# A change to a kernel

A Trainium2 kernel in raw Bass. Each change is traced through the code before it is run; then its result is given, and at the end why.

## The inputs

From the reference program:

~~~python
kernel_name = 'mk_hybrid_d1_jaxref_r4_d22c1f'
~~~

The reference program's inputs, by name, type and shape:

~~~text
L0_attn_a_x: float32 [4, 2048, 256]
L0_attn_a_W_q: float32 [256, 256]
L0_attn_a_W_k: float32 [256, 256]
L0_attn_a_W_v: float32 [256, 256]
L0_attn_a_W_o: float32 [256, 256]
L0_attn_a_b_o: float32 [256]
L0_attn_b_time_decay: float32 [256]
L0_attn_b_time_mix_k: float32 [256]
L0_attn_b_time_mix_v: float32 [256]
L0_attn_b_time_mix_r: float32 [256]
L0_attn_b_Wk: float32 [256, 256]
L0_attn_b_Wv: float32 [256, 256]
L0_attn_b_Wr: float32 [256, 256]
L0_attn_b_Wo: float32 [256, 256]
L0_ffn_W_exp: float32 [256, 1024]
L0_ffn_b_exp: float32 [1024]
L0_ffn_up_weights: float32 [10, 512, 2, 2]
L0_ffn_up_bias: float32 [1024]
L0_ffn_down_weights: float32 [10, 512, 2, 2]
L0_ffn_W_con: float32 [1024, 256]
L0_ffn_b_con: float32 [256]
L0_ffn_down_bias: float32 [256]
~~~

## The kernel

This version passes the check below. Parts that the changes do not touch are left out, as marked.

~~~python
from contextlib import ExitStack
import concourse.bass as bass
from concourse import mybir
F32 = mybir.dt.float32
BF16 = mybir.dt.bfloat16
F32R = mybir.dt.float32r
ALU = mybir.AluOpType
ACT = mybir.ActivationFunctionType
AX = mybir.AxisListType
P = 128
BATCH, SEQ, D = 4, 2048, 256
HEADS, HD = 16, 16
HID = 1024
STAGES = 10
CT = D // P
HT = HID // P
BLK = 512
TT = BLK // P
BPS = SEQ // BLK
NBLK = BATCH * BPS
EPS = 1e-5
GH = 4
HG = HEADS // GH
UNITS = BATCH * HG
KB = SEQ // P
GROUPS = SEQ // BLK
# ... lines 27 to 37 left out
class Steps:
    LEAD = 46
    RING = 3
# ... lines 41 to 47 left out
        self.first = {}
# ... lines 49 to 104 left out
    def add(self, kind, step, what):
        self.plan.setdefault(kind, []).append((step, what))
    def due(self, kind, step, u, before=True, after=True):
# ... lines 108 to 113 left out
    def peak_due(self, step, u, after=True):
# ... lines 115 to 121 left out
    def freed(self, u, z, s, par):
        i = self.banks * z + 2 * s + par
        at = i - self.RING + 1
        if i < self.RING:
            back = self.lap + i - self.RING
# ... lines 127 to 131 left out
def wait(eng, sem, value):
    if isinstance(value, int) and value <= 0:
        return
    eng.wait_ge(sem, value)
def apart(eng):
    eng.nop(nofuse=True)
# ... lines 138 to 141 left out
def consts_phase(nc, k, w):
    with ExitStack() as ctx:
        sb = lambda n, s, d=F32: ctx.enter_context(nc.sbuf_tensor(n, s, d))
        ps = lambda n, s, d=F32: ctx.enter_context(nc.psum_tensor(n, s, d))
        sem = lambda n: ctx.enter_context(nc.semaphore(n))
# ... lines 147 to 158 left out
        scaled = sb("scaled", [P, HT, D + 1])
# ... lines 160 to 170 left out
        small_loaded = sem("c_small_loaded")
# ... lines 172 to 195 left out
        block = ctx.enter_context(nc.Block())
        PAIRS = HT // 2
# ... lines 198 to 203 left out
        def _(sp):
            for n in range(LOW):
                if n >= 2:
                    sp.wait_ge(spread, n - 1)
                sp.dma_start(row[:, n % 2], w.up_weights[n].rearrange("(o k) r c -> o (k r c)", o=1))\
                    .then_inc(row_loaded[n % 2], 16)
            for i, m in enumerate((w.b_o, w.b_con, w.down_bias)):
                sp.dma_start(rows[:, i], m.rearrange("(o n) -> o n", o=1)).then_inc(rows_loaded, 16)
            sp.dma_start(k.w_o[:], w.W_o.rearrange("(t p) n -> p t n", p=P)).then_inc(small_loaded, 16)
            for i, m in enumerate((w.time_decay, w.time_mix_v, w.time_mix_r)):
                sp.dma_start(k.channel[:, i, :], m.rearrange("(t p) -> p t", p=P),
                             allow_slow_non_contiguous=True).then_inc(small_loaded, 16)
            sp.dma_start(up_bias[:], w.up_bias.rearrange("(t p) -> p t", p=P),
                         allow_slow_non_contiguous=True).then_inc(small_loaded, 16)
            sp.wait_ge(small_loaded, 5 * 16)
            for t in range(4):
                sp.wait_ge(down_copied, t + 1)
                sp.dma_start(k.down_dram[:, 2 * t:2 * t + 2], down_matrix[:, 2 * t:2 * t + 2]).then_inc(matrix_stored, 16)
            for c in range(CT):
                sp.wait_ge(matrix_copied, c + 1)
# ... lines 224 to 226 left out
        def _(pool):
# ... lines 228 to 240 left out
            pool.tensor_tensor(rows[:, 1], rows[:, 1], rows[:, 2], ALU.add).then_inc(rows_added, 1)
# ... lines 242 to 246 left out
        def _(dve):
            count = [0]
            def high_stages(which, x, stages, base):
                for m, stage in enumerate(stages):
                    src, dst = x[m % 2], x[(m + 1) % 2]
                    for n in range(PAIRS):
                        a, b = pair(stage, n)
                        for r, out in enumerate((a, b)):
# ... lines 255 to 257 left out
                            dve.scalar_tensor_tensor(
                                dst[:, out, 0:wide], src[:, b, 0:wide],
                                high_w[:, which, stage - LOW, n, rc:rc + 1], scaled[:, 2 * n + r, 0:wide],
                                ALU.mult, ALU.add).then_inc(high_done, 1)
                    dve.wait_ge(high_done, base + (m + 1) * PAIRS * 2)
            def low_stages(which, out):
                for t in range(HT):
# ... lines 265 to 267 left out
                for m in range(LOW):
# ... lines 269 to 282 left out
                    for c in range(2):
                        part = weights[:, :, c] if which == 0 else weights[:, c]
                        half = v[:, c].unsqueeze(1).broadcast_to(shape)
# ... lines 286 to 289 left out
                    dve.tensor_tensor(o, product[:, 0].rearrange("p (r b s) -> p r b s", r=2, s=s),
                                      product[:, 1].rearrange("p (r b s) -> p r b s", r=2, s=s),
                                      ALU.add).then_inc(low_stage, 1)
                    dve.wait_ge(low_stage, which * LOW + m + 1)
            dve.wait_ge(ident_step, 2)
            low_stages(0, low_up)
            high_stages(1, down_x, range(STAGES - 1, LOW - 1, -1), 0)
            low_stages(1, low_down)
            dve.wait_ge(small_loaded, 5 * 16)
            high_stages(0, up_x, range(LOW, STAGES), HIGH_OPS)
            dve.tensor_tensor(k.hidden_bias[:], up_x[HIGH % 2][:, :, D], up_bias[:], ALU.add).then_inc(bias_ready, 1)
            dve.wait_ge(bias_ready, 1)
        @block.scalar
        def _(act):
# ... lines 304 to 321 left out
            for m, stage in enumerate(range(STAGES - 1, LOW - 1, -1)):
                if m:
                    act.wait_ge(high_done, m * PAIRS * 2)
                for n in range(PAIRS):
                    a, _ = pair(stage, n)
                    for r in range(2):
                        act.activation(scaled[:, 2 * n + r, 0:D], down_x[m % 2][:, a, 0:D], ACT.Copy,
                                       scale=high_w[:, 1, stage - LOW, n, r:r + 1]).then_inc(high_scaled, 1)
            for t in range(2):
                act.wait_ge(turned, t + 1)
                act.activation(exp_cols[:, 4 * t:4 * t + 4, 0:D],
                               bank[:, 2 * t:2 * t + 2, :].rearrange("p b (t n) -> p (b t) n", n=D),
                               ACT.Copy).then_inc(exp_copied, 1)
            for i, dst in enumerate((k.w_r, wo_t)):
                act.wait_ge(turned, 3)
                act.activation(dst[:], bank[:, 4 + i].rearrange("p (a n) -> p a n", a=CT), ACT.Copy)\
                    .then_inc(square_copied, 1)
            act.wait_ge(composed, 1)
            act.activation(k.w_vo[:], bank[:, 6].rearrange("p (a n) -> p a n", a=CT), ACT.Copy).then_inc(vo_copied, 1)
            act.wait_ge(small_loaded, 5 * 16)
            act.activation(k.channel[:, 3, :], k.channel[:, 0, :], ACT.Exp).then_inc(k.setup_done, 1)
            act.wait_ge(k.setup_done, 1)
            act.activation(k.channel[:, 4, :], k.channel[:, 3, :], ACT.Exp, scale=-1.0).then_inc(k.setup_done, 1)
            for t in range(HT):
                act.wait_ge(applied, t + 1)
                act.activation(up_x[0][:, t], bank[:, t, 0:D + 1], ACT.Copy).then_inc(up_copied, 1)
            for m, stage in enumerate(range(LOW, STAGES)):
                act.wait_ge(up_copied, HT)
# ... lines 350 to 353 left out
                for n in range(PAIRS):
                    a, _ = pair(stage, n)
                    for r in range(2):
                        act.activation(scaled[:, 2 * n + r], up_x[m % 2][:, a], ACT.Copy,
                                       scale=high_w[:, 0, stage - LOW, n, 2 * r:2 * r + 1]).then_inc(high_scaled, 1)
            for t in range(4):
                act.wait_ge(down_applied, t + 1)
                act.activation(down_matrix[:, 2 * t:2 * t + 2], bank[:, t].rearrange("p (t n) -> p t n", n=D),
                               ACT.Copy).then_inc(down_copied, 1)
            for c in range(CT):
                act.wait_ge(up_turned, c + 1)
                act.activation(up_matrix[:, c], bank[:, 4 + 2 * c:6 + 2 * c].rearrange("p b n -> p (b n)"),
                               ACT.Copy).then_inc(matrix_copied, 1)
# ... lines 367 to 369 left out
        def _(pe):
            pe.wait_ge(ident_step, 2)
            pe.wait_ge(exp_loaded, 2 * 16)
            for t in range(HT):
# ... lines 374 to 399 left out
            pe.wait_ge(up_copied, HT)
# ... lines 401 to 411 left out
def project_phase(nc, k, w):
    with ExitStack() as ctx:
        sb = lambda n, s, d=F32: ctx.enter_context(nc.sbuf_tensor(n, s, d))
        sem = lambda n: ctx.enter_context(nc.semaphore(n))
# ... lines 416 to 418 left out
        x_in = sb("a_x", [P, 2, TT, D])
# ... lines 420 to 426 left out
        p_turn = ctx.enter_context(nc.psum_tensor("a_turn", [P, CT, BLK], F32))
        p_qk = ctx.enter_context(nc.psum_tensor("a_qk", [P, 2 * CT, BLK], F32))
        p_v = ctx.enter_context(nc.psum_tensor("a_v", [P, TT, D], F32))
        x_loaded = [sem(f"a_x_loaded{i}") for i in range(2)]
        stat_step = sem("a_stat_step")
        stats_done = sem("a_stats_done")
        eps_added = sem("a_eps_added")
        rstd_done = sem("a_rstd_done")
        xn_done = sem("a_xn_done")
# ... lines 436 to 445 left out
        stored = [sem(f"a_stored{i}") for i in range(2)]
        block = ctx.enter_context(nc.Block())
        x_tiles = w.x.rearrange("b (n j p) c -> (b n) p j c", n=BPS, p=P)
        def sequences(eng, body):
            for j in range(BPS):
                body(0, j)
            with eng.Fori(1, BATCH - 1) as b:
                for j in range(BPS):
                    body(b, j)
            for j in range(BPS):
                body(BATCH - 1, j)
# ... lines 457 to 459 left out
        def _(sp):
# ... lines 461 to 463 left out
            def store(b, j):
                t = b * BPS + j
                z = j % 2
                wait(sp, part1, 4 * t + 4)
                apart(sp)
                wait(sp, part2, 4 * t + 4)
                apart(sp)
                for m in range(2 * CT):
                    dst = k.q_parts if m < CT else k.k_parts
                    sp.dma_start(dst[b * CT + m % CT, :, :, j * BLK:(j + 1) * BLK].rearrange("i r s -> r i s"),
                                 part[:, z, :, m, :].bitcast(F32)).then_inc(stored[z], 16)
            def load(b, j):
                t = b * BPS + j
                wait(sp, xn_done, TT * (t - 1))
                apart(sp)
                sp.dma_start(x_in[:, j % 2], x_tiles[t]).then_inc(x_loaded[j % 2], 16)
            load(0, 0)
            load(0, 1)
            def body(b, j):
                if not (isinstance(b, int) and b == BATCH - 1 and j >= BPS - 2):
                    load(b, j + 2) if j + 2 < BPS else load(b + 1, j + 2 - BPS)
                if not (isinstance(b, int) and (b, j) == (0, 0)):
                    if j:
                        store(b, j - 1)
                    else:
                        store(b - 1, BPS - 1)
# ... lines 490 to 494 left out
        def _(pool):
            def inverse_std(b, j):
                t = b * BPS + j
                z = j % 2
                wait(pool, stats_done, TT * (t + 1))
                apart(pool)
                pool.tensor_scalar(var_eps[:, z], mean_var[:, z, :, 1], EPS, None, ALU.add).then_inc(eps_added, 1)
                wait(pool, eps_added, t + 1)
                pool.tensor_tensor(rstd[:, z], var_eps[:, z], k.minus_half[:], ALU.pow).then_inc(rstd_done, 1)
            inverse_std(0, 0)
            inverse_std(0, 1)
            def body(b, j):
                if not (isinstance(b, int) and b == BATCH - 1 and j >= BPS - 2):
                    inverse_std(b, j + 2) if j + 2 < BPS else inverse_std(b + 1, j + 2 - BPS)
            sequences(pool, body)
        @block.vector
        def _(dve):
            def statistics(b, j):
                t = b * BPS + j
                z = j % 2
                wait(dve, x_loaded[z], 16 * (b * (BPS // 2) + j // 2 + 1))
                for a in range(TT):
                    dve.bn_stats(stats[:, z, a], x_in[:, z, a]).then_inc(stat_step, 1)
                wait(dve, stat_step, TT * (t + 1))
                wait(dve, rstd_done, t - 1)
                apart(dve)
                for a in range(TT):
                    dve.bn_aggr(mean_var[:, z, a], stats[:, z, a]).then_inc(stats_done, 1)
            def norm(b, j):
                t = b * BPS + j
                z = j % 2
                wait(dve, stats_done, TT * (t + 1))
                wait(dve, rstd_done, t + 1)
                wait(dve, turned, t - 1)
                for a in range(TT):
                    dve.tensor_scalar(xn[:, z, a], x_in[:, z, a], mean_var[:, z, a, 0:1], rstd[:, z, a:a + 1],
                                      ALU.subtract, ALU.mult).then_inc(xn_done, 1)
# ... lines 532 to 540 left out
            def low_half_of_turned(b, j):
                t = b * BPS + j
                for c in range(CT):
                    wait(dve, xt_done, CT * t + c + 1)
                    dve.tensor_tensor(xt[1][:, j % 2, c], p_turn[:, c], xt[0][:, j % 2, c], ALU.subtract)\
                        .then_inc(xt_low, 1)
# ... lines 547 to 553 left out
            def body(b, j):
# ... lines 555 to 567 left out
        def _(act):
# ... lines 569 to 575 left out
            def body(b, j):
# ... lines 577 to 631 left out
def attention_phase(nc, k):
    with ExitStack() as ctx:
        sb = lambda n, s, d=F32: ctx.enter_context(nc.sbuf_tensor(n, s, d))
        ps = lambda n, s, d=F32: ctx.enter_context(nc.psum_tensor(n, s, d))
        sem = lambda n: ctx.enter_context(nc.semaphore(n))
# ... lines 637 to 695 left out
        def _(sp):
            def load(u, z, i):
                dst, src, p = [(t, s, parts) for t, s, parts in ((q_op, k.q_parts, Q_PART), (k_op, k.k_parts, K_PART))][i % 2]
                i, par = i // 4, i // 2 % 2
                sp.dma_start(dst[z][par * HALF + i * HD:par * HALF + (i + 1) * HD, :, :].bitcast(F32),
                             src[u // 2, p[i], z * HALF:(z + 1) * HALF]
                             .rearrange("(p a r) s -> a r p s", p=2, a=2)[par]).then_inc(loaded[z], 16)
# ... lines 703 to 710 left out
            def step(u, z, s, before, after):
# ... lines 712 to 746 left out
        def _(pool):
# ... lines 748 to 779 left out
            def step(u, z, s, before, after):
# ... lines 781 to 805 left out
        def _(dve):
# ... lines 807 to 823 left out
            def step(u, z, s, before, after):
# ... lines 825 to 847 left out
        def _(act):
            def step(u, z, s, before, after):
# ... lines 850 to 867 left out
        def _(pe):
# ... lines 869 to 922 left out
            def values_product(v, y, g, kind, kb, first, rounds, masked):
# ... lines 924 to 936 left out
                for h in range(GH):
                    if kind in ("full", "diag"):
                        last = product(h, kb, 0, slot[h // 2], 0, BLK, kb == 0, False)
                    elif kind == "wedge":
# ... lines 941 to 947 left out
            def step(u, z, s, before, after):
# ... lines 949 to 958 left out
                    peak_bank(v, y, j, 0).then_inc(peak_ready, 1)
# ... lines 960 to 988 stand in the diff
        x_t = [sb(f"x_t{i}", [P, CT, BLK], F32R) for i in range(2)]
        hidden = [sb(f"hidden{i}", [P, HT, BLK], F32R) for i in range(2)]
# ... lines 991 to 995 left out
        p_turn = ps("turn", [P, CT, BLK])
        p_h = ps("h", [P, 2, BLK])
# ... lines 998 to 1006 stand in the diff
        h_ready = sem("h_ready")
# ... lines 1008 to 1011 left out
        w_ready = sem("w_ready")
        w_read = sem("w_read")
# ... lines 1014 to 1061 stand in the diff
            return k.x_all[:, bass.ds(t, 1)].rearrange("p u a n -> p (u a) n")
        pieces = []
        for i in range(4):
            h = i % 2
            raw = k.x_all[:, NBLK // 2 + i].rearrange("p a n -> p (a n)")
            if i < 2:
                pieces.append((k.up_dram[:, h], raw, *[x[:, h] for x in k.up_half]))
            else:
                four = slice(h * HT // 2, (h + 1) * HT // 2)
                pieces.append((k.down_dram[:, four], raw.rearrange("p (t n) -> p t n", n=D),
# ... lines 1072 to 1078 stand in the diff
                    for i, (dram, raw, _, _) in enumerate(pieces):
                        sp.dma_start(raw, dram).then_inc(weights_loaded[i], 16)
                wait(sp, w_read, t - 1)
                apart(sp)
                sp.dma_start(x_in[:, z], x_tiles[t]).then_inc(x_loaded[z], 16)
                wait(sp, low_a, t - 1)
                apart(sp)
                wait(sp, scaled, t)
                apart(sp)
                for g in range(HG):
                    rows = slice((g % 2) * HALF, (g % 2 + 1) * HALF)
                    sp.dma_start(num[rows, z, g // 2], k.ctx[b * HG + g, j].rearrange("(h v r) s -> v h r s", h=GH, v=2)[0])\
                        .then_inc(side_loaded[z], 16)
# ... lines 1092 to 1109 stand in the diff
                wait(pool, stats_done[i], TT * (t + 1))
                apart(pool)
                pool.tensor_scalar(var_eps[:, i], mean_var[:, i, :, 1], EPS, None, ALU.add).then_inc(eps_added[i], 1)
                wait(pool, eps_added[i], t + 1)
                pool.tensor_tensor(rstd[:, i], var_eps[:, i], k.minus_half[:], ALU.pow).then_inc(rstd_done[i], 1)
            def normalise(b, j):
                t = b * BPS + j
                z = j % 2
# ... lines 1118 to 1145 stand in the diff
            def statistics(i, x, t):
                for a in range(TT):
                    dve.bn_stats(stats[:, i, a], x[:, a]).then_inc(stat_step[i], 1)
                wait(dve, stat_step[i], TT * (t + 1))
                wait(dve, rstd_done[i], t)
                apart(dve)
                for a in range(TT):
                    dve.bn_aggr(mean_var[:, i, a], stats[:, i, a]).then_inc(stats_done[i], 1)
            def norm(i, x, out, t, out_free, out_value):
                wait(dve, stats_done[i], TT * (t + 1))
                wait(dve, rstd_done[i], t + 1)
                wait(dve, out_free, out_value)
                for a in range(TT):
                    ins = dve.tensor_scalar(out[:, a], x[:, a], mean_var[:, i, a, 0:1], rstd[:, i, a:a + 1],
                                            ALU.subtract, ALU.mult)
                ins.then_inc(xn_done[i], 1)
# ... lines 1162 to 1168 stand in the diff
                        dve.tensor_copy(state[:, :, 0:1], state[:, :, BLK:BLK + 1]).then_inc(carried, 1)
# ... lines 1170 to 1186 stand in the diff
                    ins.then_inc(mixed, 1)
            def low_half_of_matrices():
                for i, (_, raw, high, low) in enumerate(pieces):
                    wait(dve, weights_high, i + 1)
                    dve.tensor_tensor(low, raw, high, ALU.subtract).then_inc(weights_low, 1)
            def low_half_of_context(b, j):
                t = b * BPS + j
                wait(dve, copied_a, t + 1)
                wait(dve, w_ready, t)
# ... lines 1196 to 1213 stand in the diff
                if first:
                    wait(dve, biased, t + 1)
                    for a in range(2):
# ... lines 1217 to 1320 stand in the diff
                        wait(act, h_low, HT * t + m + 1 - RAW)
                        act.activation(gelu[:, m % RAW], p_h[:, m % 2], ACT.Gelu,
                                       bias=k.hidden_bias[:, m:m + 1]).then_inc(gelu_done, 1)
                    if m > 0:
                        wait(act, gelu_done, HT * t + m)
                        act.activation(hidden[0][:, m - 1], gelu[:, (m - 1) % RAW], ACT.Copy).then_inc(h_high, 1)
            def high_half_of_matrices():
# ... lines 1328 to 1364 stand in the diff
                    for a in range(TT):
                        ins = pe.transpose(p_turn[:, c, a * P:(a + 1) * P], xn[:, a, c * P:(c + 1) * P], k.ident[:])
                ins.then_inc(turn_b, 1)
            def rows_product(out, left, right):
                for a in range(TT):
                    for c in range(CT):
# ... lines 1371 to 1384 stand in the diff
                    if isinstance(t, int) and t == 0:
                        wait(pe, wo_low, 1)
                    for a in range(TT):
                        for c in range(CT):
                            for l, r in HALVES:
                                ins = pe.matmul(p_w[:, a], (a_t, a_low)[l][:, c, a * P:(a + 1) * P],
                                                wo_half[r][:, c], start=(c == 0 and l + r == 0),
                                                stop=(c == CT - 1 and l == 1))
# ... lines 1393 to 1402 stand in the diff
                for m in range(HT):
                    wait(pe, gelu_done, HT * t + m - 1)
                    for c in range(CT):
                        for l, r in HALVES:
# ... lines 1407 to 1414 stand in the diff
                for a in range(lo, hi):
                    for m in range(HT):
                        for l, r in HALVES:
                            ins = pe.matmul(p_y[:, a], hidden[l][:, m, a * P:(a + 1) * P], k.down_half[r][:, m],
# ... lines 1419 to 1441 stand in the diff
    k.q_parts = nc.dram_tensor("q_parts", (UNITS // 2, 2, P, SEQ), F32, kind="Internal").ap()
    k.k_parts = nc.dram_tensor("k_parts", (UNITS // 2, 2, P, SEQ), F32, kind="Internal").ap()
    k.ctx = nc.dram_tensor("ctx", (UNITS, GROUPS, P, BLK), F32, kind="Internal").ap()
    k.inv = nc.dram_tensor("inv", (UNITS, GROUPS, P, GH * BLK // P), F32, kind="Internal").ap()
    k.up_dram = nc.dram_tensor("up_matrix_dram", (P, CT, HID), F32, kind="Internal").ap()
    k.down_dram = nc.dram_tensor("down_matrix_dram", (P, HT, D), F32, kind="Internal").ap()
    with ExitStack() as ctx:
        sb = lambda n, s, d=F32: ctx.enter_context(nc.sbuf_tensor(n, s, d))
        k.ident = sb("ident", [P, P])
        k.ident_b = sb("ident_b", [P, P], BF16)
        k.minus_half = sb("minus_half", [P, TT])
        k.row_bias = sb("row_bias", [P, 2, D])
        k.hidden_bias = sb("hidden_bias", [P, HT])
        k.channel = sb("channel", [P, 5, CT])
        k.w_o = sb("w_o", [P, CT, D])
        k.w_r = sb("w_r", [P, CT, D])
        k.w_vo = sb("w_vo", [P, CT, D])
        k.setup_done = ctx.enter_context(nc.semaphore("setup_done"))
        consts_phase(nc, k, w)
        with nc.sbuf_tensor("v_all", [P, UNITS, KB, GH * HD], F32) as v_all:
            k.v_all = v_all
            project_phase(nc, k, w)
            attention_phase(nc, k)
        with ExitStack() as late:
# ... lines 1466 to 1473 stand in the diff
        "L0_attn_b_time_mix_r": "time_mix_r", "L0_attn_b_Wk": "Wk", "L0_attn_b_Wv": "Wv",
        "L0_attn_b_Wr": "Wr", "L0_attn_b_Wo": "Wo", "L0_ffn_W_exp": "W_exp", "L0_ffn_b_exp": "b_exp",
# ... lines 1476 to 1478 left out
def kernel(**inputs):
# ... lines 1480 to 1490 left out
    out = nc.dram_tensor("out_0", (BATCH, SEQ, D), _mybir.dt.float32, kind="ExternalOutput").ap()
# ... lines 1492 to 1494 left out
~~~

## The check

Each version is built for the chip and then run in the instruction-level simulator with its race detector on. The run must end, and the outputs must be finite and agree with the reference within bounds. A version can fail by a data race, a semaphore race, a deadlock, NaN or inf, wrong values, a read of memory that it has not written, or a refusal by the build. The simulator fills memory that was never written with NaN and refuses most reads of bytes that still belong to an earlier tile. The race detector takes semaphore waits and drains, with what follows from them, as order. Queue order serves between TensorE's matmuls and transposes, except in the row-tile case below; on another engine it does not order a compute instruction's write after an earlier compute instruction's read, whatever the distance. It also counts as data races, when nothing orders them, two engines on one PSUM bank and 32-partition quadrant, reads included; two matmuls from different row tiles of one tiling mode into one bank and quadrant; and two Pool instructions in which different Q7 cores both read or both write the same 16 partitions, the cores being counted from each operand's start partition. A wait on an engine's compute instruction covers its earlier compute instructions. Most reads of SBUF or PSUM bytes last written under another tensor's name are refused, padding included.

## Change 1, to the kernel above

~~~diff
--- before.py
+++ after.py
@@ -960,29 +960,25 @@
                 for v, rel, *what in ST.due("pv", s, u, before, after):
                     values_product(v, (z + rel) % 2, *what)
             units(pe, step)
-def block_pass(nc, k, w, first):
-    name = "d" if first else "e"
-    norms = (1,) if first else (0, 1)
+def block_passes(nc, k, w):
     RAW = 4
     with ExitStack() as ctx:
-        sb = lambda n, s, d=F32: ctx.enter_context(nc.sbuf_tensor(f"{name}_{n}", s, d))
-        ps = lambda n, s, d=F32: ctx.enter_context(nc.psum_tensor(f"{name}_{n}", s, d))
-        sem = lambda n: ctx.enter_context(nc.semaphore(f"{name}_{n}"))
-        x_in = sb("x_in", [P, 2 if first else 1, TT, D])
-        if not first:
-            side = sb("side", [P, 2, TT, D])
-        a_t = sb("a_t", [P, CT, BLK], F32R if first else F32)
-        if first:
-            num = sb("num", [P, 2, CT, BLK])
-            inv = sb("inv", [P, CT, BLK])
-            a_low = sb("a_low", [P, CT, BLK], F32R)
-            wo_half = [sb(f"wo_half{i}", [P, CT, D], F32R) for i in range(2)]
-        else:
-            state = sb("state", [P, CT, 1 + BLK])
-            diff = sb("diff", [P, CT, BLK])
-            gate = diff[:].rearrange("p c n -> p (c n)").rearrange("p (a n) -> p a n", a=TT)
-            v_in = sb("v_in", [P, CT, BLK])
-            r_in = sb("r_in", [P, CT, BLK])
+        sb = lambda n, s, d=F32: ctx.enter_context(nc.sbuf_tensor(f"d_{n}", s, d))
+        ps = lambda n, s, d=F32: ctx.enter_context(nc.psum_tensor(f"d_{n}", s, d))
+        sem = lambda n: ctx.enter_context(nc.semaphore(f"d_{n}"))
+        x_in = sb("x_in", [P, 2, TT, D])
+        num = sb("num", [P, 2, CT, BLK])
+        inv = sb("inv", [P, CT, BLK])
+        a_t = sb("a_t", [P, CT, BLK], F32R)
+        a_low = sb("a_low", [P, CT, BLK], F32R)
+        wo_half = [sb(f"wo_half{i}", [P, CT, D], F32R) for i in range(2)]
+        mix_t = a_t[:].bitcast(F32)
+        r_in = a_low[:].bitcast(F32)
+        v_in = inv
+        side = num[:].rearrange("p z c n -> p z (c n)").rearrange("p z (a n) -> p z a n", a=TT)
+        state = sb("state", [P, CT, 1 + BLK])
+        diff = sb("diff", [P, CT, BLK])
+        gate = diff[:].rearrange("p c n -> p (c n)").rearrange("p (a n) -> p a n", a=TT)
         x_mid = sb("x_mid", [P, 2, TT, D])
         x_bias = sb("x_bias", [P, 2, TT, D])
         xn = sb("xn", [P, TT, D])
@@ -998,9 +994,8 @@
         p_y = ps("y", [P, TT, D])
         p_w = ps("w", [P, TT, D])
         p_wide = p_w[:].rearrange("p a n -> p (a n)").rearrange("p (c n) -> p c n", c=CT)
-        p_layer = p_w if first else p_turn[:].rearrange("p c n -> p (c n)").rearrange("p (a n) -> p a n", a=TT)
-        if not first:
-            turn_a = sem("turn_a")
+        p_mix = p_turn[:].rearrange("p c n -> p (c n)").rearrange("p (a n) -> p a n", a=TT)
+        turn_a = sem("turn_a")
         copied_a = sem("copied_a")
         turn_b = sem("turn_b")
         copied_b = sem("copied_b")
@@ -1014,48 +1009,51 @@
         bias_done = sem("bias_done")
         y_ready = sem("y_ready")
         x_ready = sem("x_ready")
-        stat_step = {i: sem(f"stat_step{i}") for i in norms}
-        stats_done = {i: sem(f"stats_done{i}") for i in norms}
-        eps_added = {i: sem(f"eps_added{i}") for i in norms}
-        rstd_done = {i: sem(f"rstd_done{i}") for i in norms}
-        xn_done = {i: sem(f"xn_done{i}") for i in norms}
-        if first:
-            biased = sem("biased")
-            scaled = sem("scaled")
-            side_loaded = [sem(f"side_loaded{i}") for i in range(2)]
-            weights_loaded = [sem(f"weights_loaded{i}") for i in range(4)]
-            weights_high = sem("weights_high")
-            wo_high = sem("wo_high")
-            wo_low = sem("wo_low")
-            low_a = sem("low_a")
-            weights_low = sem("weights_low")
-            x_loaded = [sem(f"x_loaded{i}") for i in range(2)]
-        else:
-            r_ready = sem("r_ready")
-            gate_done = sem("gate_done")
-            mid_ready = sem("mid_ready")
-            carried = sem("carried")
-            summed = sem("summed")
-            diffed = sem("diffed")
-            mixed = sem("mixed")
-            stored = [sem(f"stored{i}") for i in range(2)]
+        stat_step = [sem(f"stat_step{i}") for i in range(2)]
+        stats_done = [sem(f"stats_done{i}") for i in range(2)]
+        eps_added = [sem(f"eps_added{i}") for i in range(2)]
+        rstd_done = [sem(f"rstd_done{i}") for i in range(2)]
+        xn_done = [sem(f"xn_done{i}") for i in range(2)]
+        biased = sem("biased")
+        scaled = sem("scaled")
+        side_loaded = [sem(f"side_loaded{i}") for i in range(2)]
+        weights_loaded = [sem(f"weights_loaded{i}") for i in range(4)]
+        weights_high = sem("weights_high")
+        wo_high = sem("wo_high")
+        wo_low = sem("wo_low")
+        low_a = sem("low_a")
+        weights_low = sem("weights_low")
+        x_loaded = [sem(f"x_loaded{i}") for i in range(2)]
+        r_ready = sem("r_ready")
+        gate_done = sem("gate_done")
+        mid_ready = sem("mid_ready")
+        carried = sem("carried")
+        summed = sem("summed")
+        diffed = sem("diffed")
+        mixed = sem("mixed")
+        stored = [sem(f"stored{i}") for i in range(2)]
         block = ctx.enter_context(nc.Block())
         tiles = "b (n j p) c -> (b n) p j c"
         x_tiles = w.x.rearrange(tiles, n=BPS, p=P)
         out_tiles = w.out.rearrange(tiles, n=BPS, p=P)
         LAST = (BATCH - 1, BPS - 1)
-        def sequences(eng, body):
+        def sequence(eng, body, first):
             for j in range(BPS):
-                body(0, j)
+                body(first, 0, j)
             with eng.Fori(1, BATCH - 1) as b:
                 for j in range(BPS):
-                    body(b, j)
+                    body(first, b, j)
             for j in range(BPS):
-                body(BATCH - 1, j)
-        def following(b, j):
+                body(first, BATCH - 1, j)
+        def sequences(eng, body):
+            sequence(eng, body, True)
+            sequence(eng, body, False)
+        def following(first, b, j):
             if isinstance(b, int) and (b, j) == LAST:
-                return None
-            return (b, j + 1) if j + 1 < BPS else (b + 1, 0)
+                return (False, 0, 0) if first else None
+            return (first, b, j + 1) if j + 1 < BPS else (first, b + 1, 0)
+        def along(first, b, j):
+            return b * BPS + j + (0 if first else NBLK)
         def resident(t):
             if isinstance(t, int):
                 return k.x_all[:, t]
@@ -1072,7 +1070,7 @@
                                *[x[:, four] for x in k.down_half]))
         @block.sync
         def _(sp):
-            def load(b, j):
+            def load(first, b, j):
                 t = b * BPS + j
                 z = j % 2
                 if (t if isinstance(t, int) else 0) == 1:
@@ -1092,18 +1090,16 @@
                     sp.dma_start(inv[rows, g // 2],
                                  k.inv[b * HG + g, j].rearrange("(h x) y -> h (x y)", h=GH).unsqueeze(1)
                                  .broadcast_to([GH, HD, BLK])).then_inc(side_loaded[z], 16)
-            def store(b, j):
+            def store(first, b, j):
                 t = b * BPS + j
                 z = j % 2
-                wait(sp, x_ready, t + 1)
+                wait(sp, x_ready, along(first, b, j) + 1)
                 apart(sp)
                 sp.dma_start(out_tiles[t], side[:, z]).then_inc(stored[z], 16)
-            if first:
-                sequences(sp, load)
-            else:
-                sequences(sp, store)
-                for z in range(2):
-                    sp.wait_ge(stored[z], 16 * NBLK // 2)
+            sequence(sp, load, True)
+            sequence(sp, store, False)
+            for z in range(2):
+                sp.wait_ge(stored[z], 16 * NBLK // 2)
         @block.gpsimd
         def _(pool):
             def inverse_std(i, t):
@@ -1118,28 +1114,25 @@
                 wait(pool, side_loaded[z], 16 * 2 * HG * (b * (BPS // 2) + j // 2 + 1))
                 apart(pool)
                 pool.tensor_tensor(num[:, z], num[:, z], inv[:], ALU.mult).then_inc(scaled, 1)
-            def body(b, j):
-                t = b * BPS + j
+            def body(first, b, j):
+                t = along(first, b, j)
                 z = j % 2
-                after = following(b, j)
+                after = following(first, b, j)
+                if after and after[0]:
+                    normalise(*after[1:])
+                elif after:
+                    inverse_std(0, after[1] * BPS + after[2])
                 if first:
-                    if after:
-                        normalise(*after)
                     wait(pool, x_loaded[z], 16 * (b * (BPS // 2) + j // 2 + 1))
                     for a in range(TT):
                         ins = pool.tensor_tensor(x_in[:, z, a], x_in[:, z, a], k.row_bias[:, 0], ALU.add)
                     ins.then_inc(biased, 1)
-                elif after:
-                    inverse_std(0, t + 1)
                 inverse_std(1, t)
                 wait(pool, x_ready, t - 1)
                 for a in range(TT):
                     ins = pool.tensor_tensor(x_bias[:, z, a], x_mid[:, z, a], k.row_bias[:, 1], ALU.add)
                 ins.then_inc(bias_done, 1)
-            if first:
-                normalise(0, 0)
-            else:
-                inverse_std(0, 0)
+            normalise(0, 0)
             sequences(pool, body)
         @block.vector
         def _(dve):
@@ -1162,7 +1155,7 @@
             def decay_sum(b, j, step):
                 t = b * BPS + j
                 if step == 0:
-                    wait(dve, copied_a, t + 1)
+                    wait(dve, copied_a, along(False, b, j) + 1)
                     if j == 0:
                         dve.memset(state[:, :, 0:1], 0.0).then_inc(carried, 1)
                     else:
@@ -1170,17 +1163,17 @@
                     wait(dve, carried, t + 1)
                     for c in range(CT):
                         dve.tensor_tensor_scan(state[:, c, 1:BLK + 1],
-                                               k.channel[:, 4, c:c + 1].broadcast_to([P, BLK]), a_t[:, c],
+                                               k.channel[:, 4, c:c + 1].broadcast_to([P, BLK]), mix_t[:, c],
                                                state[:, c, 0:1], ALU.mult, ALU.add).then_inc(summed, 1)
                 elif step == 1:
                     wait(dve, summed, CT * (t + 1))
                     for c in range(CT):
-                        dve.tensor_tensor(diff[:, c], a_t[:, c], state[:, c, 0:BLK], ALU.subtract)\
+                        dve.tensor_tensor(diff[:, c], mix_t[:, c], state[:, c, 0:BLK], ALU.subtract)\
                             .then_inc(diffed, 1)
                 else:
                     m, out = ((2, r_in), (1, v_in))[step - 2]
                     wait(dve, diffed, CT * (t + 1))
-                    wait(dve, w_ready, t)
+                    wait(dve, w_ready, along(False, b, j))
                     for c in range(CT):
                         ins = dve.scalar_tensor_tensor(out[:, c], diff[:, c], k.channel[:, m, c:c + 1],
                                                        state[:, c, 0:BLK], ALU.mult, ALU.add)
@@ -1196,18 +1189,18 @@
                 for c in range(CT):
                     ins = dve.tensor_tensor(a_low[:, c], num[:, j % 2, c], a_t[:, c], ALU.subtract)
                 ins.then_inc(low_a, 1)
-            def low_half_of_turned(b, j):
-                t = b * BPS + j
+            def low_half_of_turned(first, b, j):
+                t = along(first, b, j)
                 for c in range(CT):
                     wait(dve, copied_b, CT * t + c + 1)
                     dve.tensor_tensor(x_t[1][:, c], p_turn[:, c], x_t[0][:, c], ALU.subtract).then_inc(low_b, 1)
-            def low_half_of_hidden(b, j, m):
-                t = b * BPS + j
+            def low_half_of_hidden(first, b, j, m):
+                t = along(first, b, j)
                 wait(dve, h_high, HT * t + m + 1)
                 dve.tensor_tensor(hidden[1][:, m], gelu[:, m % RAW], hidden[0][:, m], ALU.subtract)\
                     .then_inc(h_low, 1)
-            def front(b, j):
-                t = b * BPS + j
+            def front(first, b, j):
+                t = along(first, b, j)
                 z = j % 2
                 wait(dve, w_ready, t + 1)
                 wait(dve, bias_done, t - 1)
@@ -1217,104 +1210,92 @@
                         ins = dve.tensor_tensor(x_mid[:, z, 2 * a:2 * a + 2], p_w[:, 2 * a:2 * a + 2],
                                                 x_in[:, z, 2 * a:2 * a + 2], ALU.add)
                     ins.then_inc(w_read, 1)
+                    wait(dve, w_read, t + 1)
                 else:
-                    wait(dve, gate_done, t + 1)
+                    wait(dve, gate_done, b * BPS + j + 1)
                     for a in range(2):
-                        ins = dve.tensor_tensor(gate[:, 2 * a:2 * a + 2], p_layer[:, 2 * a:2 * a + 2],
+                        ins = dve.tensor_tensor(gate[:, 2 * a:2 * a + 2], p_mix[:, 2 * a:2 * a + 2],
                                                 gate[:, 2 * a:2 * a + 2], ALU.mult)
                     ins.then_inc(w_read, 1)
                     wait(dve, w_read, t + 1)
-                    ins = dve.tensor_tensor(x_mid[:, z], gate, resident(t), ALU.add)
-                ins.then_inc(mid_ready, 1) if not first else None
-                if first:
-                    wait(dve, w_read, t + 1)
-                else:
-                    wait(dve, mid_ready, t + 1)
+                    dve.tensor_tensor(x_mid[:, z], gate, resident(b * BPS + j), ALU.add).then_inc(mid_ready, 1)
+                    wait(dve, mid_ready, b * BPS + j + 1)
                 statistics(1, x_mid[:, z], t)
                 norm(1, x_mid[:, z], xn, t, turn_b, t)
             def statistics_front(b, j):
-                if not first:
-                    t = b * BPS + j
-                    statistics(0, resident(t), t)
+                t = b * BPS + j
+                wait(dve, x_ready, t + 1)
+                statistics(0, resident(t), t)
             def norm_front(b, j):
-                if not first:
-                    t = b * BPS + j
-                    norm(0, resident(t), x_in[:, 0], t, turn_a, t)
-            def back(b, j):
-                t = b * BPS + j
+                t = b * BPS + j
+                norm(0, resident(t), x_in[:, 0], t, turn_a, t)
+            def back(first, b, j):
+                t = along(first, b, j)
                 z = j % 2
                 wait(dve, y_ready, t + 1)
                 wait(dve, bias_done, t + 1)
-                if not first and not (isinstance(t, int) and t < 2):
+                if not first and not (isinstance(b, int) and b == 0 and j < 2):
                     wait(dve, stored[z], 16 * (b * (BPS // 2) + j // 2))
                 out = resident(t) if first else side[:, z]
                 for a in range(2):
                     ins = dve.tensor_tensor(out[:, 2 * a:2 * a + 2], p_y[:, 2 * a:2 * a + 2],
                                             x_bias[:, z, 2 * a:2 * a + 2], ALU.add)
                 ins.then_inc(x_ready, 1)
-            for j in range(2):
-                statistics_front(0, j)
-                norm_front(0, j)
-            if not first:
-                for step in range(4):
-                    decay_sum(0, 0, step)
-            else:
-                dve.wait_ge(wo_high, 1)
-                dve.tensor_tensor(wo_half[1][:], k.w_o[:], wo_half[0][:], ALU.subtract).then_inc(wo_low, 1)
-                low_half_of_context(0, 0)
-            front(0, 0)
-            if first:
-                low_half_of_matrices()
-            low_half_of_turned(0, 0)
-            def body(b, j):
-                after = following(b, j)
+            dve.wait_ge(wo_high, 1)
+            dve.tensor_tensor(wo_half[1][:], k.w_o[:], wo_half[0][:], ALU.subtract).then_inc(wo_low, 1)
+            low_half_of_context(0, 0)
+            front(True, 0, 0)
+            low_half_of_matrices()
+            low_half_of_turned(True, 0, 0)
+            def body(first, b, j):
+                after = following(first, b, j)
                 later = after and following(*after)
                 for m in range(HT):
-                    if after and not first and m < 4:
-                        decay_sum(*after, m)
-                    low_half_of_hidden(b, j, m)
-                    if after and first and m == 2:
-                        low_half_of_context(*after)
-                    if later and m == 4:
-                        statistics_front(*later)
-                if later:
-                    norm_front(*later)
+                    if after and not after[0] and m < 4:
+                        decay_sum(*after[1:], m)
+                    low_half_of_hidden(first, b, j, m)
+                    if after and after[0] and m == 2:
+                        low_half_of_context(*after[1:])
+                    if later and not later[0] and m == 4:
+                        statistics_front(*later[1:])
+                if later and not later[0]:
+                    norm_front(*later[1:])
                 if after:
                     front(*after)
                     low_half_of_turned(*after)
-                back(b, j)
+                back(first, b, j)
             sequences(dve, body)
         @block.scalar
         def _(act):
-            def copy_a(b, j):
-                t = b * BPS + j
+            def copy_a(first, b, j):
+                t = along(first, b, j)
                 if first:
                     wait(act, scaled, t + 1)
                     wait(act, w_ready, t)
                     act.activation(a_t[:], num[:, j % 2], ACT.Copy).then_inc(copied_a, 1)
                 else:
-                    wait(act, turn_a, t + 1)
-                    wait(act, diffed, CT * t)
+                    wait(act, turn_a, b * BPS + j + 1)
+                    wait(act, diffed, CT * (b * BPS + j))
                     for c in range(CT):
-                        ins = act.activation(a_t[:, c], p_wide[:, c], ACT.Copy)
+                        ins = act.activation(mix_t[:, c], p_wide[:, c], ACT.Copy)
                     ins.then_inc(copied_a, 1)
-            def copy_b(b, j):
-                t = b * BPS + j
+            def copy_b(first, b, j):
+                t = along(first, b, j)
                 wait(act, turn_b, t + 1)
                 wait(act, h_ready, HT * t)
                 for c in range(CT):
                     act.activation(x_t[0][:, c], p_turn[:, c], ACT.Copy).then_inc(copied_b, 1)
-            def gate_of(b, j):
+            def gate_of(first, b, j):
                 if not first:
                     t = b * BPS + j
                     wait(act, r_ready, t + 1)
                     wait(act, mixed, 2 * t + 2)
-                    wait(act, w_read, t)
+                    wait(act, w_read, along(first, b, j))
                     for a in range(2):
                         ins = act.activation(gate[:, 2 * a:2 * a + 2], p_w[:, 2 * a:2 * a + 2], ACT.Sigmoid)
                     ins.then_inc(gate_done, 1)
-            def gelus(b, j, lo, hi):
-                t = b * BPS + j
+            def gelus(first, b, j, lo, hi):
+                t = along(first, b, j)
                 for m in range(lo, hi + (hi == HT)):
                     if m < HT:
                         wait(act, h_ready, HT * t + m + 1)
@@ -1328,37 +1309,34 @@
                 for i, (_, raw, high, _) in enumerate(pieces):
                     wait(act, weights_loaded[i], 16)
                     act.activation(high, raw, ACT.Copy).then_inc(weights_high, 1)
-            if first:
-                act.activation(wo_half[0][:], k.w_o[:], ACT.Copy).then_inc(wo_high, 1)
-            copy_a(0, 0)
-            gate_of(0, 0)
-            if first:
-                high_half_of_matrices()
-            copy_b(0, 0)
-            def body(b, j):
-                after = following(b, j)
+            act.activation(wo_half[0][:], k.w_o[:], ACT.Copy).then_inc(wo_high, 1)
+            copy_a(True, 0, 0)
+            high_half_of_matrices()
+            copy_b(True, 0, 0)
+            def body(first, b, j):
+                after = following(first, b, j)
                 if after:
                     copy_a(*after)
-                gelus(b, j, 0, HT)
+                gelus(first, b, j, 0, HT)
                 if after:
                     gate_of(*after)
                     copy_b(*after)
             sequences(act, body)
         @block.tensor
         def _(pe):
-            def turns_a(b, j):
+            def turns_a(first, b, j):
                 if first:
                     return
                 t = b * BPS + j
                 wait(pe, xn_done[0], t + 1)
-                wait(pe, w_read, t)
+                wait(pe, w_read, along(first, b, j))
                 for c in range(CT):
                     for a in range(TT):
                         ins = pe.transpose(p_wide[:, c, a * P:(a + 1) * P], x_in[:, 0, a, c * P:(c + 1) * P],
                                            k.ident[:])
                 ins.then_inc(turn_a, 1)
-            def turns_b(b, j):
-                t = b * BPS + j
+            def turns_b(first, b, j):
+                t = along(first, b, j)
                 wait(pe, xn_done[1], t + 1)
                 wait(pe, low_b, CT * t)
                 for c in range(CT):
@@ -1371,14 +1349,14 @@
                         ins = pe.matmul(out[:, a], left[:, c, a * P:(a + 1) * P], right[:, c],
                                         start=(c == 0), stop=(c == CT - 1))
                 return ins
-            def gate_product(b, j):
+            def gate_product(first, b, j):
                 if not first:
                     t = b * BPS + j
-                    wait(pe, copied_a, t + 1)
+                    wait(pe, copied_a, along(first, b, j) + 1)
                     wait(pe, mixed, 2 * t + 1)
                     rows_product(p_w, r_in, k.w_r).then_inc(r_ready, 1)
-            def layer_product(b, j):
-                t = b * BPS + j
+            def layer_product(first, b, j):
+                t = along(first, b, j)
                 if first:
                     wait(pe, low_a, t + 1)
                     wait(pe, w_read, t)
@@ -1393,10 +1371,10 @@
                     ins.then_inc(w_ready, 1)
                 else:
                     wait(pe, low_b, CT * t)
-                    wait(pe, mixed, 2 * t + 2)
-                    rows_product(p_layer, v_in, k.w_vo).then_inc(w_ready, 1)
-            def up(b, j):
-                t = b * BPS + j
+                    wait(pe, mixed, 2 * (b * BPS + j) + 2)
+                    rows_product(p_mix, v_in, k.w_vo).then_inc(w_ready, 1)
+            def up(first, b, j):
+                t = along(first, b, j)
                 wait(pe, low_b, CT * (t + 1))
                 if first and isinstance(t, int) and t == 0:
                     wait(pe, weights_low, 4)
@@ -1407,8 +1385,8 @@
                             ins = pe.matmul(p_h[:, m % 2], k.up_half[l][:, c, m * P:(m + 1) * P], x_t[r][:, c],
                                             start=(c == 0 and l + r == 0), stop=(c == CT - 1 and l == 1))
                     ins.then_inc(h_ready, 1)
-            def down(b, j, lo, hi):
-                t = b * BPS + j
+            def down(first, b, j, lo, hi):
+                t = along(first, b, j)
                 if lo == 0:
                     wait(pe, h_low, HT * (t + 1))
                     wait(pe, x_ready, t)
@@ -1419,23 +1397,21 @@
                                             start=(m == 0 and l + r == 0), stop=(m == HT - 1 and l == 1))
                 if hi == TT:
                     ins.then_inc(y_ready, 1)
-            turns_a(0, 0)
-            gate_product(0, 0)
-            layer_product(0, 0)
-            turns_b(0, 0)
-            def body(b, j):
-                after = following(b, j)
+            layer_product(True, 0, 0)
+            turns_b(True, 0, 0)
+            def body(first, b, j):
+                after = following(first, b, j)
                 if after:
                     turns_a(*after)
-                up(b, j)
+                up(first, b, j)
                 if after:
                     gate_product(*after)
                     layer_product(*after)
-                    down(b, j, 0, TT - 1)
+                    down(first, b, j, 0, TT - 1)
                     turns_b(*after)
-                    down(b, j, TT - 1, TT)
+                    down(first, b, j, TT - 1, TT)
                 else:
-                    down(b, j, 0, TT)
+                    down(first, b, j, 0, TT)
             sequences(pe, body)
 def hybrid_block(nc, w):
     k = Shared()
@@ -1466,8 +1442,7 @@
             k.x_all = late.enter_context(nc.sbuf_tensor("x_all", [P, NBLK, TT, D], F32))
             k.up_half = [late.enter_context(nc.sbuf_tensor(f"up_half{i}", [P, CT, HID], F32R)) for i in range(2)]
             k.down_half = [late.enter_context(nc.sbuf_tensor(f"down_half{i}", [P, HT, D], F32R)) for i in range(2)]
-            block_pass(nc, k, w, True)
-            block_pass(nc, k, w, False)
+            block_passes(nc, k, w)
 _INS = {"L0_attn_a_x": "x", "L0_attn_a_W_q": "W_q", "L0_attn_a_W_k": "W_k", "L0_attn_a_W_v": "W_v",
         "L0_attn_a_W_o": "W_o", "L0_attn_a_b_o": "b_o", "L0_attn_b_time_decay": "time_decay",
         "L0_attn_b_time_mix_k": "time_mix_k", "L0_attn_b_time_mix_v": "time_mix_v",
~~~

### Trace

1. Hunks in order.
- Allocation: `block_pass`, run twice, becomes `block_passes`, run once. `x_in`, `num`, `inv`, `a_t`, `a_low`, `wo_half`, `state` and `diff` now live together; `mix_t`, `r_in`, `v_in` and `side` become views of `a_t`, `a_low`, `inv` and `num`.
- PSUM: `p_mix` is a view of `p_turn`; `p_wide` still views `p_w`.
- Semaphores: both sets exist at once. `along` counts 0..31 for shared ones; pass-two ones keep 0..15.
- `sequence`/`following`: the step after (True,3,3) is (False,0,0).
- SP: all loads, then all stores. Pool, DVE, ACT, PE: bodies take `first`; prologues are kept only for pass one.
- `hybrid_block`: one call replaces two.

2. Loop hand-over. The static tail has body (True,3,2) with `after=(True,3,3)`, `later=(False,0,0)`; body (True,3,3) has `after=(False,0,0)`, `later=(False,0,1)`. Inside `Fori(1, BATCH - 1)`, b is a register, so the LAST test is skipped. Body b=2, j=3 gives (b+1,0) and (b+1,1), both still in pass one. The last body of pass two gives None, and `after and ...` keeps `later` None.

3. `statistics_front(0,0)` runs in DVE body 14 at m=4 behind `wait(dve, x_ready, 1)`. By then `back` has run for tiles 0..13, so `x_ready` is 14. The read of `resident(0)` follows its writer. For pass-two t=15 the value is 16, reached when body 15 of pass one ended.

4. Can `norm_front(0,0)` in body 14 hang? It needs `rstd_done[0]` ≥ 1, from Pool body 15's `inverse_std(0, 0)`. Pool body 14 asks for `x_ready` ≥ 13 and `stats_done[1]` ≥ 60, both from DVE bodies up to 13. Pool body 15 opens with `inverse_std(0,0)`, needing `stats_done[0]` ≥ 4 from body 14, m=4. Then it adds the bias to tile 15, which `front(True,3,3)` awaits later in DVE body 14. No cycle appears.

5. `norm_front(0,0)` writes `x_in[:, 0]`, which held tile 14. Its last reader is `front(True,3,2)` in body 13, closed by `wait(dve, w_read, t + 1)` with 15. No later load targets that half. The second such write waits `turn_a` ≥ 1, after PE read it.

6. `a_t` as `mix_t`: ACT's first pass-two write waits `turn_a` ≥ 1. PE issues `turns_a(False,0,0)` after `layer_product(True,3,3)`, and the Trainium skill's TensorE page says matmuls complete in program order. DVE's read of `a_t` ended at `low_a` 16, which PE awaited. The overwrite is ordered.

7. `a_low` as `r_in` and `inv` as `v_in`: `wait(dve, w_ready, along(False, b, j))` is 16 at the first trip, hence after pass one's last product. The chain `w_ready` ← `low_a` ← `copied_a` ← `scaled` covers Pool's last read of `inv`. In a middle trip, t=5, it is 21, so `layer_product(False, t=4)` has finished with both.

8. `num` as `side`: 2*512 and 4*256 both give 1024 elements, so the view is legal. The first writes come in `back(False,0,0)`, after step 7's chain. From j=2 on, `stored[z]` ≥ 16 guards reuse. `store` waits `x_ready` ≥ 17 for its first tile.

9. `p_w` at the seam: `turns_a` waits `w_read` ≥ 16; `gate_product` waits `copied_a` ≥ 17 and `mixed` ≥ 1; `gate_of` waits `r_ready` ≥ 1. `p_mix` waits `low_b` ≥ 32, after both readers of `p_turn`, because `low_half_of_turned` itself waits `copied_b`. `turns_b(False,0,0)` waits `xn_done[1]` ≥ 17, which follows the DVE read of `p_mix` in `front`.

10. Counters: `statistics(1)` at t=16 needs `rstd_done[1]` ≥ 16, given by Pool body 15; `bias_done` 15 is reached there as well. `h_ready` continues at 128 through `along`. Final `stored[z]` is 16*8 = 128. Nothing restarts from zero with a shared count.

11. Space, since lifetimes were merged. Per partition, outside the pass: `ident` 512, `ident_b` 256, `minus_half` 16, `row_bias` 2048, `hidden_bias` 32, `channel` 40, three weights 6144; together 9048. `x_all` is 16*4*256*4 = 65536, `up_half` 16384, `down_half` 16384. Subtotal 107352. `v_all` has left its `with` by then.

12. Inside the pass: `x_in` 8192, `num` 8192, `inv` 4096, `a_t` 4096, `a_low` 4096, `wo_half` 4096, `state` 2*513*4 = 4104, `diff` 4096, `x_mid` 8192, `x_bias` 8192, `xn` 4096, `x_t` 8192, `hidden` 2*8*512*4 = 32768. Subtotal 102408, so 209760 with step 11.

13. `gelu` is declared in left-out lines, but `gelu[:, m % RAW]` with RAW = 4 receives 512-column banks: 8192 bytes in fp32, 4096 even at two bytes an element. The total is 217952, or at the very least 213856, plus a few hundred bytes of statistics. The Trainium skill's SBUF page gives 224 KiB active less a 16 KiB DMA-descriptor scratch, about 208 KiB = 212992 usable. Both totals exceed it, the likely one by about 5 KiB.

14. Does the same count fit the passing code? Its first pass lacks `state` and `diff`: 201560 + 8192 = 209752 plus small tiles. Its second has `x_in` 4096, `side` 8192, `a_t`, `diff`, `v_in`, `r_in` at 4096 each and `state` 4104, which again gives 209760 with `gelu`. Both lie some 3 KB under 212992. The merge adds 8200 bytes net: `state` and `diff` find no older buffer to share. The line that constructs the builder is left out, so a smaller scratch reserve cannot be excluded; with the whole 224 KiB (229376) the total would fit.

15. Weighing: the seam between passes is ordered at every alias checked; its riskiest access, the write of `x_in[:, 0]` in body 14, is closed by `wait(dve, w_read, t + 1)`. The one fault found is space, met at build time before anything runs: about 218 KB per partition against 212992 bytes. The forecast is a refusal by the build for lack of SBUF, with doubt left by the unseen builder setting.

Verdict before the run: the build refuses it (chance of passing: 35 in 100).

### Result

The version was refused by the build.

~~~text
AssertionError: ran out of SBUF while allocating tensor d_gelu (dt.float32[128, 4, 512]); need 8192B, have 3008B (base=226336, top=229344)
  line 1467, in kernel: hybrid_block(nc, SimpleNamespace(out=out, **args))
  line 1445, in hybrid_block: block_passes(nc, k, w)
  line 987, in block_passes: gelu = sb("gelu", [P, RAW, BLK])
  line 966, in <lambda>: sb = lambda n, s, d=F32: ctx.enter_context(nc.sbuf_tensor(f"d_{n}", s, d))
~~~

## Trying a fix

Steps 13 and 14 name this fault: merged lifetimes exceed SBUF. In the message, `d_gelu` needs 8192B and has 3008B, between base 226336 and top 229344. A repair must free 5184 bytes plus room for the small statistics tiles; `x_in[:, 1]` and `wo_half` are idle in pass two.

~~~diff
--- before.py
+++ after.py
@@ -972,12 +972,13 @@
         a_t = sb("a_t", [P, CT, BLK], F32R)
         a_low = sb("a_low", [P, CT, BLK], F32R)
-        wo_half = [sb(f"wo_half{i}", [P, CT, D], F32R) for i in range(2)]
+        state_r = sb("state", [P, CT, 1 + BLK], F32R)
+        wo_half = [state_r[:, i, 0:BLK].rearrange("p (c n) -> p c n", c=CT) for i in range(2)]
         mix_t = a_t[:].bitcast(F32)
         r_in = a_low[:].bitcast(F32)
         v_in = inv
         side = num[:].rearrange("p z c n -> p z (c n)").rearrange("p z (a n) -> p z a n", a=TT)
-        state = sb("state", [P, CT, 1 + BLK])
-        diff = sb("diff", [P, CT, BLK])
-        gate = diff[:].rearrange("p c n -> p (c n)").rearrange("p (a n) -> p a n", a=TT)
+        state = state_r[:].bitcast(F32)
+        gate = x_in[:, 1]
+        diff = gate.rearrange("p a n -> p (a n)").rearrange("p (c n) -> p c n", c=CT)
         x_mid = sb("x_mid", [P, 2, TT, D])
         x_bias = sb("x_bias", [P, 2, TT, D])
@@ -1243,5 +1244,5 @@
                 ins.then_inc(x_ready, 1)
             dve.wait_ge(wo_high, 1)
-            dve.tensor_tensor(wo_half[1][:], k.w_o[:], wo_half[0][:], ALU.subtract).then_inc(wo_low, 1)
+            dve.tensor_tensor(wo_half[1], k.w_o[:], wo_half[0], ALU.subtract).then_inc(wo_low, 1)
             low_half_of_context(0, 0)
             front(True, 0, 0)
@@ -1310,5 +1311,5 @@
                     wait(act, weights_loaded[i], 16)
                     act.activation(high, raw, ACT.Copy).then_inc(weights_high, 1)
-            act.activation(wo_half[0][:], k.w_o[:], ACT.Copy).then_inc(wo_high, 1)
+            act.activation(wo_half[0], k.w_o[:], ACT.Copy).then_inc(wo_high, 1)
             copy_a(True, 0, 0)
             high_half_of_matrices()
~~~

The views save 4096 bytes each, so 11200 remain before `gelu` and 3008 after it, enough for statistics. The first `state` write follows `copied_a` 17 and `w_ready` 16, past the last `wo_half` product. The first `diff` write follows `w_read` 16, past the last read of `x_in[:, 1]`. Remaining risks are mixed F32 and F32R views of one tensor and an unseen ordering fault at the seam; a pass is more likely. Chance of passing: 83 in 100.

The patched version was refused by the build.

~~~text
DOES NOT COMPILE: [INTERNAL_ERROR] [NCC_INLA001] Unhandled exception with message: === BIR verification failed ===
Reason: Instruction output is consumed by FP32r matmult I-19834 but is not rounded to FP32r
Instruction: I-17055
Opcode: TensorScalarPtr
Instruction Source: (TensorScalarPtr: I-17055)Source Kernel "kernel:"File "kernel.py",line 1166
Output index: 0
Argument AP:
Access Pattern: [[1026,128],[1,512]]
Offset: 1
Memory Location: {d_state}@SB<0,152576>(128x4104)#Internal DebugInfo: <d_state||[128, 2, 513]>
[cut]
~~~

### A second try, on top of the first

The first cause held: allocation now succeeds. But that patch put F32 scan outputs into `d_state`, whose bytes the F32R product reads as `wo_half`, and the cut message refuses exactly this: offset 1, 512 elements, not rounded to FP32r. The change's own views likely hide the same slip: `mix_t` and `r_in` put F32 writes into `a_t` and `a_low`. A repair must give every F32 tensor of pass two F32 storage within the same space. `inv` can lie in `state`, and `num` can hold `mix_t` and `v_in`. `r_in` can reuse `mix_t`, because `diffed` closes its readers, and the next `copy_a` waits for `turn_a`, queued behind `gate_product`. `side` then gives way to `x_mid`, free after `bias_done`, with the `stored` wait moved to `front`.

~~~diff
--- before.py
+++ after.py
@@ -969,14 +969,12 @@
         x_in = sb("x_in", [P, 2, TT, D])
         num = sb("num", [P, 2, CT, BLK])
-        inv = sb("inv", [P, CT, BLK])
+        state = sb("state", [P, CT, 1 + BLK])
+        inv = state[:, :, 0:BLK]
         a_t = sb("a_t", [P, CT, BLK], F32R)
         a_low = sb("a_low", [P, CT, BLK], F32R)
-        state_r = sb("state", [P, CT, 1 + BLK], F32R)
-        wo_half = [state_r[:, i, 0:BLK].rearrange("p (c n) -> p c n", c=CT) for i in range(2)]
-        mix_t = a_t[:].bitcast(F32)
-        r_in = a_low[:].bitcast(F32)
-        v_in = inv
-        side = num[:].rearrange("p z c n -> p z (c n)").rearrange("p z (a n) -> p z a n", a=TT)
-        state = state_r[:].bitcast(F32)
+        wo_half = [sb(f"wo_half{i}", [P, CT, D], F32R)[:] for i in range(2)]
+        mix_t = num[:, 0]
+        r_in = mix_t
+        v_in = num[:, 1]
         gate = x_in[:, 1]
         diff = gate.rearrange("p a n -> p (a n)").rearrange("p (c n) -> p c n", c=CT)
@@ -1089,5 +1087,5 @@
                     sp.dma_start(num[rows, z, g // 2], k.ctx[b * HG + g, j].rearrange("(h v r) s -> v h r s", h=GH, v=2)[0])\
                         .then_inc(side_loaded[z], 16)
-                    sp.dma_start(inv[rows, g // 2],
+                    sp.dma_start(state[rows, g // 2, 0:BLK],
                                  k.inv[b * HG + g, j].rearrange("(h x) y -> h (x y)", h=GH).unsqueeze(1)
                                  .broadcast_to([GH, HD, BLK])).then_inc(side_loaded[z], 16)
@@ -1097,5 +1095,5 @@
                 wait(sp, x_ready, along(first, b, j) + 1)
                 apart(sp)
-                sp.dma_start(out_tiles[t], side[:, z]).then_inc(stored[z], 16)
+                sp.dma_start(out_tiles[t], x_mid[:, z]).then_inc(stored[z], 16)
             sequence(sp, load, True)
             sequence(sp, store, False)
@@ -1115,5 +1113,5 @@
                 wait(pool, side_loaded[z], 16 * 2 * HG * (b * (BPS // 2) + j // 2 + 1))
                 apart(pool)
-                pool.tensor_tensor(num[:, z], num[:, z], inv[:], ALU.mult).then_inc(scaled, 1)
+                pool.tensor_tensor(num[:, z], num[:, z], inv, ALU.mult).then_inc(scaled, 1)
             def body(first, b, j):
                 t = along(first, b, j)
@@ -1215,4 +1213,6 @@
                 else:
                     wait(dve, gate_done, b * BPS + j + 1)
+                    if not (isinstance(b, int) and b == 0 and j < 2):
+                        wait(dve, stored[z], 16 * (b * (BPS // 2) + j // 2))
                     for a in range(2):
                         ins = dve.tensor_tensor(gate[:, 2 * a:2 * a + 2], p_mix[:, 2 * a:2 * a + 2],
@@ -1236,7 +1236,5 @@
                 wait(dve, y_ready, t + 1)
                 wait(dve, bias_done, t + 1)
-                if not first and not (isinstance(b, int) and b == 0 and j < 2):
-                    wait(dve, stored[z], 16 * (b * (BPS // 2) + j // 2))
-                out = resident(t) if first else side[:, z]
+                out = resident(t) if first else x_mid[:, z]
                 for a in range(2):
                     ins = dve.tensor_tensor(out[:, 2 * a:2 * a + 2], p_y[:, 2 * a:2 * a + 2],
~~~

No F32 instruction now writes `a_t`, `a_low` or `wo_half`, and the space total equals the first patch's. `state` follows `copied_a` 17, after the last use of `inv`; `v_in` follows `w_ready` 16. The store of tile t-2 needs only `x_ready` from an earlier body, so the moved `stored` wait cannot deadlock. Remaining risks are the strided `inv` view and a seam fault that the refused builds have hidden; a pass is more likely. Chance of passing: 82 in 100.

The patched version passed the check.

The run confirms that space and the rounding refusal are both gone; the patched version was not run on a chip. The patch cures both faults. That `a_t` and `a_low` would also have been refused stays untested. "must give every F32 tensor" is too strong: plain F32 products in pass one would also do. "needs only `x_ready`" leaves out the earlier loads and stores on SP's queue. The patch also moves an order: tile t-2 must be stored before `front`, not `back`, of tile t writes `x_mid`.

## Why change 1 failed

All tensors open at one time, those of outer scopes included, must fit together below the top; the message gives that limit, and the code gives the sizes. Before the change, each `block_pass` call freed its tensors through its own `ExitStack`.

The second rule comes from the verifier's message: within one tensor, an arithmetic instruction's write into bytes that an FP32r matmul reads must be rounded to FP32r; this kernel's DMAs from its internal DRAM tensors through `.bitcast(F32)` are not refused. It refused the first patch's own view of `state`, although the waits put that write after the last product that reads those bytes. Before the change, `a_t` was `F32R if first else F32`, a separate tensor in each pass, so no F32 write of pass two met an F32R product.

On a chip. The build refuses this version, so no program exists and nothing reaches a chip.

The trace in hindsight. The forecast was right. Steps 11 to 14 decided it: 209760 bytes before `gelu`, plus 8192, against 212992, is 4960 over. The message's 5184 is that figure plus 192 in the base and 32 off the top (229344 against 229376).

One false detail, in step 10: "`bias_done` 15 is reached there as well". Pool body 14 makes the fifteenth increment; body 15 brings it to 16.

Step 13 guessed the type of `gelu` from left-out lines; the message prints float32[128, 4, 512]. Step 14 left the reserve open; the base's excess of 16576 makes a counted 16384-byte reserve likely.

Steps 6 and 7 checked the views `mix_t` and `r_in` for order alone and did not ask about rounding. The seam was not run for this version. The patched version ran it and passed, with other homes for `mix_t`, `r_in`, `v_in`, `inv`, `diff`, `gate` and the output.

To carry over. When two phases that freed their buffers in turn are merged into one allocation scope, add up per partition every tensor now live together, and compare with the SBUF limit less the 16 KiB scratch; views over older buffers help only for the tensors they cover, and an arithmetic instruction's unrounded F32 output should not be written, through a view of the same tensor, over bytes that an F32R matmul reads, even where waits put the write after the read.
